# Layer 1 edge scores for shared spill chunks: computed once per chunk through diagonal products and kept in a PSUM ring over four banks

A Trainium2 kernel in raw Bass, reviewed for correctness before it was run.

## The reference

~~~python
import numpy as np
import jax
import jax.numpy as jnp
def _softmax(x, axis=-1):
    return jax.nn.softmax(x, axis=axis)
def _gelu(x):
    return jax.nn.gelu(x, approximate=True)
def _silu(x):
    return jax.nn.silu(x)
def _sigmoid(x):
    return jax.nn.sigmoid(x)
def _layernorm(x, axis=-1, eps=1e-05):
    m = jnp.mean(x, axis=axis, keepdims=True)
    v = jnp.var(x, axis=axis, keepdims=True)
    return (x - m) / jnp.sqrt(v + eps)
def _scatter_add(tgt, idx, src, axis=0):
    return tgt.at[idx].add(src)
def _segment_sum(src, seg, n):
    return jax.ops.segment_sum(src, seg, n)
kernel_name = 'mk_adj_preln_d2_adj_r2_7977ea'
def setup_inputs(seed: int=0):
    np.random.seed(seed)
    _w = jnp.asarray
    def _rec_inputs():
        import jax
        import jax.numpy as jnp
        _gk = jax.random.key(seed)
        x = -0.0005207 + 1.001 * jax.random.normal(jax.random.fold_in(_gk, 1), (8192, 128), jnp.float32)
        _a = jax.random.bernoulli(jax.random.fold_in(_gk, 2), 0.000976562, (8192, 8192))
        adj = _a.astype(jnp.int32)
        return (x, adj)
    x, adj = _rec_inputs()
    def _L0_gnn_setup():
        import jax, jax.numpy as jnp
        import numpy as np
        N, D, H = (4096, 128, 128)
        KEEP_RATIO = 0.5
        TEMP = 1.0
        COS_EPS = 0.0001
        NEG = -9000000000000000.0
        def _cos_normalize(x):
            n = jnp.linalg.norm(x, axis=-1, keepdims=True)
            return x / jnp.maximum(n, COS_EPS)
        key = jax.random.key(seed)
        k1, k2, k3, k4 = jax.random.split(key, 4)
        features = jax.random.normal(k1, (N, D), dtype=jnp.float32)
        adj = jax.random.randint(k2, (N, N), 0, 2, dtype=jnp.int32)
        Wq = jax.random.normal(k3, (H, D), dtype=jnp.float32) * 0.001
        Wk = jax.random.normal(k4, (H, D), dtype=jnp.float32) * 0.001
        return {'features': features, 'adj': adj, 'Wq': Wq, 'Wk': Wk}
    _L0_gnn_all = _L0_gnn_setup()
    _L0_gnn_in = {k: v for k, v in _L0_gnn_all.items() if k in ('Wq', 'Wk')}
    del _L0_gnn_all
    def _L1_gnn_setup():
        import jax, jax.numpy as jnp
        import numpy as np
        N = 4096
        D_IN = 128
        D_OUT = 128
        NEG_INF = -9000000000000000.0
        key = jax.random.key(seed)
        k1, k2, k3, k4 = jax.random.split(key, 4)
        node_features = jax.random.normal(k1, (N, D_IN), dtype=jnp.float32)
        adjacency_matrix = jax.random.randint(k2, (N, N), 0, 2, dtype=jnp.int32)
        W = jax.random.normal(k3, (D_OUT, D_IN), dtype=jnp.float32) / np.sqrt(D_IN)
        b_W = jnp.zeros((D_OUT,), dtype=jnp.float32)
        a_vec = jax.random.normal(k4, (2 * D_OUT,), dtype=jnp.float32) / np.sqrt(2 * D_OUT)
        b_a = jnp.zeros((1,), dtype=jnp.float32)
        return {'node_features': node_features, 'adjacency_matrix': adjacency_matrix, 'W': W, 'b_W': b_W, 'a_vec': a_vec, 'b_a': b_a}
    _L1_gnn_all = _L1_gnn_setup()
    _L1_gnn_in = {k: v for k, v in _L1_gnn_all.items() if k in ('W', 'b_W', 'a_vec', 'b_a')}
    del _L1_gnn_all
    return {'x': x, 'adj': adj, 'L0_gnn_Wq': _L0_gnn_in['Wq'], 'L0_gnn_Wk': _L0_gnn_in['Wk'], 'L1_gnn_W': _L1_gnn_in['W'], 'L1_gnn_b_W': _L1_gnn_in['b_W'], 'L1_gnn_a_vec': _L1_gnn_in['a_vec'], 'L1_gnn_b_a': _L1_gnn_in['b_a']}
def reference(x, adj, L0_gnn_Wq, L0_gnn_Wk, L1_gnn_W, L1_gnn_b_W, L1_gnn_a_vec, L1_gnn_b_a):
    import jax
    import jax.numpy as jnp
    def _L0_gnn_ref(features, adj, Wq, Wk):
        import jax, jax.numpy as jnp
        import numpy as np
        N, D, H = (4096, 128, 128)
        KEEP_RATIO = 0.5
        TEMP = 1.0
        COS_EPS = 0.0001
        NEG = -9000000000000000.0
        def _cos_normalize(x):
            n = jnp.linalg.norm(x, axis=-1, keepdims=True)
            return x / jnp.maximum(n, COS_EPS)
        Qn = _cos_normalize(features @ Wq.T)
        Kn = _cos_normalize(features @ Wk.T)
        raw_att = Kn @ Qn.T
        att = jnp.where(adj > 0, raw_att, NEG) * TEMP
        att = jax.nn.softmax(att, axis=1)
        prop_fea = att @ features
        adj_mask = (jnp.sum(adj, axis=1) > 0).astype(features.dtype)[:, None]
        prop_fea = adj_mask * prop_fea + (1.0 - adj_mask) * features
        return (1.0 - KEEP_RATIO) * prop_fea + KEEP_RATIO * features
    def _L1_gnn_ref(node_features, adjacency_matrix, W, b_W, a_vec, b_a):
        import jax, jax.numpy as jnp
        import numpy as np
        N = 4096
        D_IN = 128
        D_OUT = 128
        NEG_INF = -9000000000000000.0
        h = node_features @ W.T + b_W
        a1, a2 = (a_vec[:D_OUT], a_vec[D_OUT:])
        e = (h @ a1)[:, None] + (h @ a2)[None, :] + b_a[0]
        e = jnp.where(e > 0, e, 0.2 * e)
        scores = jnp.where(adjacency_matrix > 0, e, jnp.float32(NEG_INF))
        attention = jax.nn.softmax(scores, axis=1)
        h_prime = attention @ h
        return h_prime
    h = jnp.maximum(_layernorm(x, axis=-1), 0.0)
    x = x + _L0_gnn_ref(h, adj, L0_gnn_Wq, L0_gnn_Wk)
    h = jnp.maximum(_layernorm(x, axis=-1), 0.0)
    x = x + _L1_gnn_ref(h, adj, L1_gnn_W, L1_gnn_b_W, L1_gnn_a_vec, L1_gnn_b_a)
    return x
_drawn_inputs = setup_inputs
def setup_inputs(seed=0):
    import zlib
    import numpy as np
    out = dict(_drawn_inputs(seed))
    spreads = {'L1_gnn_b_W': (0.0, 0.1)}
    factors = {}
    for name, (base, spread) in spreads.items():
        noise = np.random.default_rng([zlib.crc32(name.encode()), seed]).standard_normal(out[name].shape)
        drawn = base * np.exp(spread * noise) if base else spread * noise
        out[name] = jnp.asarray(drawn.astype(out[name].dtype))
    for name, factor in factors.items():
        out[name] = (out[name] * factor).astype(out[name].dtype)
    return out
~~~

## The kernel before

This version passed the check below.

Parts that the change does not touch are left out, as marked.

~~~python
import concourse.bass as bass
from concourse import mybir
from contextlib import ExitStack
class Chain:
    def __init__(self, eng, sem):
        self.eng, self.sem, self.at, self.n = eng, sem, 0, 0
    def __call__(self, instruction):
        self.n += 1
        instruction.then_inc(self.sem, 1)
        self.eng.wait_ge(self.sem, self.at + self.n)
    def add(self, instruction):
        self.n += 1
        instruction.then_inc(self.sem, 1)
        return self.n
    def wait(self, n):
        self.eng.wait_ge(self.sem, self.at + n)
    def loop(self, i, first, per):
        self.start, self.first, self.per = self.at + self.n, first, per
        self.at, self.n = self.start + (i - first) * per, 0
    def ended(self, end):
        assert self.n == self.per, (self.n, self.per)
        self.at, self.n = self.start + (end - self.first) * self.per, 0
# ... lines 23 to 32 left out
def adjacency_layers(nc, x, adj, wq, wk, w, b_w, a_vec, b_a, out):
    fp32, fp16, bf16, i32, fp8 = mybir.dt.float32, mybir.dt.float16, mybir.dt.bfloat16, mybir.dt.int32, mybir.dt.float8e4
    ALU, ACT, AX = mybir.AluOpType, mybir.ActivationFunctionType, mybir.AxisListType
    N, D = x.shape
    P = 128
    T = N // P
    PAIRS = T // 2
    TB = 4
    NB = T // TB
    BITS, POS = 16, 8
    WORDS = N // BITS
    HALF = WORDS // 2
    TOP = 16
    ROUNDS = 3
# ... lines 47 to 49 left out
    S, K = 24, 5
    QT, C = 8, 27
    NQ = T // QT
    SPAN = ((0, 4), (2, 8), (5, 11), (8, 14), (12, 18), (15, 21), (18, 24), (21, 27))
    GIVEN = (range(0, 4), range(4, 8), range(8, 11), range(11, 14), range(14, 18), range(18, 21), range(21, 24), range(24, 27))
    SETS = ((range(0, 2), range(2, 4)), (range(4, 6), range(6, 8)), (range(8, 11),), (range(11, 14),),
            (range(14, 16), range(16, 18)), (range(18, 21),), (range(21, 24),), (range(24, 27),))
    MOST, WIDE = 4, 6 * P
    SLOTS = K + MOST
    PAIRED = [(end - first) for first, end in SPAN]
    AT1, MASKS1 = 8, 10
    GR1, CR1 = 7, 28
    RN, ONE = D, D + 1
    ROW = D + 2
    CODE, ID, OFF, REC = D, D + S, D + S + 1, D + S + 2
    EPS, COS_EPS, LEAK, KEEP = 1e-5, 1e-4, 0.2, 0.5
    FAR = 1e38
    OUT = float(1 << 113)
    DENSE_FAR = 3e38
    RING, PIECE_BITS = 6, 4
    PIECE, PIECES = PIECE_BITS * WORDS, BITS // PIECE_BITS
    GR, CR, HR, DR = 5, 20, 8, 3
    LEAD = 3
    AHEAD = 2 * LEAD
    tab0 = nc.dram_tensor("tab0", (N + 1, ROW), fp32).ap()
    tab1 = nc.dram_tensor("tab1", (N + 1, ROW), fp32).ap()
    kp_tab = nc.dram_tensor("kp_tab", (N, D), fp32).ap()
# ... lines 77 to 88 left out
    with ctx:
        def sb(name, shape, dt=fp32):
            return ctx.enter_context(nc.sbuf_tensor(name, shape, dt))
        def sem(name):
            return ctx.enter_context(nc.semaphore(name))
# ... lines 94 to 117 left out
        A_W = RING * PIECE + T * REC + (GR * K + CR) * ROW + CR * REC
# ... lines 119 to 127 left out
        G = [take(K * ROW).rearrange("p (s c) -> p s c", s=K) for _ in range(GR)]
# ... lines 129 to 142 left out
        W = [[Wc[:, c, :] for c in range(6)],
             [*(Wc[:, c, :] for c in range(6, 9)), *(proj[:, c * D:(c + 1) * D] for c in range(3))]]
        meanb = Wc[:, 0, :]
        R = [sb(f"R{p}", [P, WIDE]) for p in range(2)]
# ... lines 147 to 159 left out
        FLAT = 4 * TOP
# ... lines 161 to 170 left out
        ps = [ctx.enter_context(nc.psum_tensor(f"ps{i}", [P, 512], fp32))[:, :] for i in range(8)]
        keys_ps = ps[0:2]
        pv_ps, E_ps, second_ps, off_ps = ps[2:4], ps[4:6], ps[6], ps[7]
        off0_ps = ps[2]
        def spread(a, n):
            return a.unsqueeze(2).to_broadcast([P, a.shape[1], n])
        def repeat(a, n):
            return a.unsqueeze(1).to_broadcast([P, n, a.shape[1]])
        s_w, s_const, s_cpool, s_cdve = sem("weights_loaded"), sem("constants_made"), sem("pool_chain"), sem("const_chain")
# ... lines 180 to 208 left out
        def constants_gpsimd(pool):
            link = Chain(pool, s_cpool)
            link(nc.gpsimd.memset(ident[:, :], 0.0))
            nc.gpsimd.affine_select(out=ident[:, :], in_=ident[:, :], compare_op=ALU.not_equal,
                                    fill=1.0, base=0, pattern=[[-1, P]], channel_multiplier=1).then_inc(s_const, 1)
            nc.gpsimd.memset(column[:, :], 1.0).then_inc(s_const, 1)
            nc.gpsimd.memset(ones16[:, :], 1.0).then_inc(s_const, 1)
            nc.gpsimd.iota(word_at[:, :], [[0, 2], [1, HALF]], base=0, channel_multiplier=0,
                           allow_small_or_imprecise_dtypes=True).then_inc(s_const, 1)
            link(nc.gpsimd.memset(below[:, :], 0.0))
            nc.gpsimd.affine_select(out=below[:, :], in_=below[:, :], compare_op=ALU.is_ge,
                                    fill=1.0, base=0, pattern=[[-1, P]], channel_multiplier=1).then_inc(s_const, 1)
            nc.gpsimd.iota(iota[:, :], [[1, WIDE]], base=0, channel_multiplier=0,
                           allow_small_or_imprecise_dtypes=True).then_inc(s_const, 1)
            nc.gpsimd.iota(slot_at[:, :], [[1, S]], base=0, channel_multiplier=0,
                           allow_small_or_imprecise_dtypes=True).then_inc(s_const, 1)
            nc.gpsimd.iota(edge_at[:, :], [[P, C]], base=K, channel_multiplier=1,
                           allow_small_or_imprecise_dtypes=True).then_inc(s_const, 1)
            nc.gpsimd.iota(code0[:, :, :, :], [[0, 2], [HALF, 2], [0, TOP]], base=1 - EXP0 * WORDS,
                           channel_multiplier=0, allow_small_or_imprecise_dtypes=True).then_inc(s_const, 1)
            nc.gpsimd.iota(own_code[:, :], [[TB * P, NB], [1, TB]], base=1, channel_multiplier=TB,
                           allow_small_or_imprecise_dtypes=True).then_inc(s_const, 1)
            nc.gpsimd.iota(owner[:, :, ID], [[0, PAIRS], [P, 2]], base=0, channel_multiplier=1,
                           allow_small_or_imprecise_dtypes=True).then_inc(s_const, 1)
        CONSTANTS = 11
        def weights_tensor(pe):
            pe.wait_ge(s_const, 2)
            pe.wait_ge(s_w, 128)
            nc.tensor.transpose(ps[3][:, 0:D], wraw[:, 0:D], ident[:, :])
            nc.tensor.transpose(ps[3][:, D:2 * D], wraw[:, D:2 * D], ident[:, :])
            nc.tensor.matmul(ps[3][:, 2 * D:3 * D], wraw[:, D:2 * D], wraw[:, 0:D], start=True, stop=True).then_inc(s_wt, 1)
            nc.tensor.transpose(ps[7][:, 0:D], wraw[:, 2 * D:3 * D], ident[:, :])
            nc.tensor.matmul(ps[7][:, D:D + 2], wraw[:, 2 * D:3 * D], avec[:, :], start=True, stop=True)
            nc.tensor.matmul(ps[7][:, 2 * D:3 * D], column[0:1, 0:1].to_broadcast([1, P]), brow[0:1, 0:D], start=True, stop=True)
            pe.wait_ge(s_asum, 1)
            nc.tensor.matmul(ps[7][:, 3 * D:3 * D + 1], bcol[:, 0:1].to_broadcast([P, P]), asum[:, :], start=True, stop=False)
            nc.tensor.matmul(ps[7][:, 3 * D:3 * D + 1], column[0:1, 0:1].to_broadcast([1, P]), brow[0:1, D:D + 1], start=False,
                             stop=True).then_inc(s_wt, 1)
        def constants_vector(dve, link):
            link.add(nc.vector.memset(eps[:, :], EPS))
# ... lines 249 to 260 left out
            for b in range(BITS):
                nc.vector.tensor_scalar(fold[:, b, :], ident[:, :], float(1 << (POS + b + ONE8)), None,
                                        ALU.mult).then_inc(s_cdve, 1)
        MADE = 2 + HR + 2 + QT + BITS
# ... lines 265 to 275 left out
        COPIED = 5
        class Second:
# ... lines 278 to 317 left out
            def tensor_tr(self, pe, i):
# ... lines 319 to 321 left out
                for p in range(2):
                    last = nc.tensor.transpose(second_ps[:, p * D:(p + 1) * D], h2[:, p, :], ident[:, :])
                last.then_inc(self.tr, 1)
            def scalar_hT(self, act, i):
# ... lines 326 to 330 left out
            def tensor_pr(self, pe, i):
                pe.wait_ge(self.hT, i + 1)
                for p in range(2):
                    last = nc.tensor.matmul(second_ps[:, p * 256:p * 256 + ROW], hT2[:, p * D:(p + 1) * D], wa[:, :],
                                            start=True, stop=True)
                last.then_inc(self.pr, 1)
            def scalar_rows(self, act, i):
# ... lines 338 to 348 left out
        s_var, s_dev, s_n2, s_nrm = sem("t0_variances"), sem("t0_deviations"), sem("t0_norms2"), sem("t0_norms")
        s_ln, s_h, s_tr, s_hT = sem("t0_stats"), sem("t0_h"), sem("t0_transposed"), sem("t0_hT")
        s_qk, s_k, s_sq, s_rows, s_kp = sem("t0_qk"), sem("t0_k"), sem("t0_squares"), sem("t0_rows"), sem("t0_keys")
        s_tst, s_kc, s_res0 = [sem(f"t0_stored_{p}") for p in range(HR)], sem("t0_keys_copied"), sem("t0_residuals")
        s_free, s_n, s_off = sem("keys_free"), sem("spill_counts"), sem("spill_offsets")
        s_took = sem("spill_offsets_taken")
        s_R, s_E, s_Eev, s_idx = sem("owner_mask"), sem("owner_rows"), sem("owner_rows_copied"), sem("shared_idx_written")
        s_own, s_last = sem("own_idx_written"), sem("last_own_gathered")
        s_g = [[sem(f"{tag}_gathered_{q}") for q in range(GR)] for tag in ("own", "spill")]
        s_prod, s_red, s_ex = sem("l0_products"), sem("l0_scores"), sem("l0_weights")
        s_dg, s_W, s_pv, s_fin = sem("l0_diag"), sem("l0_spill_weights"), sem("l0_weighted"), sem("l0_finished")
        s_ch0, s_flagT, s_flag, s_miss = sem("l0_chain"), sem("flag_transposed"), sem("flag_set"), sem("flag_columns")
        second = Second("second", block_rows_of)
        pos[0] = 0
        R1 = [take(WIDE) for _ in range(4)]
        mask = [take(WIDE // 2).bitcast(bf16) for _ in range(MASKS1)]
        sc = [take(K + WIDE) for _ in range(2)]
        WT = [take(WIDE).rearrange("p (s c) -> p s c", c=P) for _ in range(2)]
        outb = [take(D) for _ in range(4)]
        assert pos[0] <= RING * PIECE
        pos[0] = g_at
        GO = [take(K * ROW).rearrange("p (s c) -> p s c", s=K) for _ in range(GR1)]
        GS = take(CR1 * ROW).rearrange("p (s c) -> p s c", s=CR1)
        rest = [h2[:, p, :] for p in range(2)]
        ends = cand[:, :, :, :].rearrange("p a r s -> p (a r s)")[:, 0:T].rearrange("p (q u) -> p q u", u=QT)
        assert pos[0] - g_at <= (GR * K + CR) * ROW + CR * REC
        negm, share = sb("negm", [P, 2]), sb("share", [P, 2])
        T_ps, WT_ps, out_ps = (ps[0], ps[7]), ps[2:4], ps[4:6]
        mean_ps = ps[5]
        s_taken = sem("l1_edge_scores_taken")
        s_hm, s_mean, s_ch1 = sem("mean_h"), sem("mean_row"), sem("l1_chain")
        s_R1 = sem("l1_owner_mask")
        s_go = [*s_g[0], *s_g[1][0:GR1 - GR]]
        go_before = [16 * K * len(range(q, T, GR)) for q in range(GR)]
        go_before[(T - 1) % GR] -= 16 * (K - 3)
        go_before += [16 * sum(len(GIVEN[t % QT]) for t in range(q, T, GR)) for q in range(GR)]
        s_gs = [sem(f"l1_spill_gathered_{u}") for u in range(QT)]
        s_T, s_sc, s_ex1, s_tr1 = sem("l1_edge_scores"), sem("l1_scores"), sem("l1_exp"), sem("l1_weights_transposed")
        s_WT, s_dg1, s_pv1, s_rows1 = sem("l1_spill_weights"), sem("l1_diag"), sem("l1_weighted"), sem("l1_rows")
        s_out = [sem(f"l1_stored_{q}") for q in range(4)]
        def span(t):
            first, end = SPAN[t % QT]
            return first, end - first
        def runs(t):
            g, n = C * (t // QT) + GIVEN[t % QT][0], len(GIVEN[t % QT])
            a = min(n, CR - g % CR)
            return [(0, a, g % CR)] + ([(a, n, 0)] if a < n else [])
        def shared(t, c):
            v = t if c in GIVEN[t % QT] else t - 1
            return v, K + c - GIVEN[v % QT][0], (C * (t // QT) + c) % CR
        def paired(t):
            return sum(PAIRED) * (t // QT) + sum(PAIRED[0:t % QT])
        def sets(t):
            return sum(map(len, SETS)) * (t // QT) + sum(map(len, SETS[0:t % QT]))
        def made(t):
            return 2 * t + sum(len(runs(v)) for v in range(t))
        def red(t):
            return K * t + C * (t // QT) + GIVEN[t % QT][0]
        def spilled(t):
            return 16 * sum(len(GIVEN[v % QT]) for v in range(t % GR, t + 1, GR))
        def masks1_scalar(act, t):
            first, n = span(t)
            r, m = R1[t % 4][:, 0:n * P], mask[t % MASKS1][:, 0:n * P]
            if t >= MASKS1:
                act.wait_ge(s_taken, 2 * (t - MASKS1 + 1))
            nc.scalar.activation(r, iota[:, 0:n * P], ACT.Abs, bias=middle[:, t:t + 1]).then_inc(s_R1, 1)
            act.wait_ge(s_R1, 2 * t + 1)
            nc.scalar.activation(m, r, ACT.Relu, bias=reach[:, t:t + 1], scale=OUT).then_inc(s_R1, 1)
        def lists_sync(sp):
            for t in range(T):
                sp.wait_ge(s_rows1, t + 1)
                sp.dma_start(out_b[t // TB, t % TB], outb[t % 4]).then_inc(s_out[t % 4], 16)
            for q in range(4):
                sp.wait_ge(s_out[q], 16 * (T // 4))
        def lists_gpsimd(pool):
            second.all_stored(pool)
            for t in range(T):
                (h, u), q = divmod(t, QT), t % GR1
                if t >= GR1:
                    pool.wait_ge(s_pv1, t - GR1 + 1)
                for c in GIVEN[u]:
                    pool.indirect_dma_start(
                        out=GS[:, (C * h + c) % CR1, :], out_offset=None, in_=tab1,
                        in_offset=bass.IndirectOffsetOnAxis(ap=idx_shared[:, h, c:c + 1], axis=0),
                        bounds_check=None).then_inc(s_gs[u], 16)
                for s in range(K):
                    pool.indirect_dma_start(
                        out=GO[q][:, s, :], out_offset=None, in_=tab1,
                        in_offset=bass.IndirectOffsetOnAxis(ap=idx_own[:, t, s:s + 1], axis=0),
                        bounds_check=None).then_inc(s_go[q], 16)
        def lists_tensor(pe):
            pe.wait_ge(s_hm, 1)
            nc.tensor.matmul(mean_ps[:, 0:D], hmean[:, 0:1].to_broadcast([P, P]), wa[:, 0:D], start=True,
                             stop=True).then_inc(s_mean, 1)
            def edge_scores(t):
                (h, u), (first, n) = divmod(t, QT), span(t)
                pe.wait_ge(s_gs[u], 16 * len(GIVEN[u]) * (h + 1))
                if t >= 1:
                    pe.wait_ge(s_taken, 2 * t)
                for c in range(n):
                    last = nc.tensor.matmul(T_ps[c // 4][:, c % 4 * P:(c % 4 + 1) * P],
                                            GS[:, (C * h + first + c) % CR1, D:D + 1].to_broadcast([P, P]), ident[:, :],
                                            start=True, stop=True)
                last.then_inc(s_T, 1)
            def transposes(t):
                p, (first, n) = t % 2, span(t)
                pe.wait_ge(s_ex1, t + 1)
                if t >= 1:
                    pe.wait_ge(s_WT, 2 * t)
                for c in range(n):
                    last = nc.tensor.transpose(WT_ps[c // 4][:, c % 4 * P:(c % 4 + 1) * P],
                                               sc[p][:, K + c * P:K + (c + 1) * P], ident[:, :])
                last.then_inc(s_tr1, 1)
            def weighted(t):
                p, q, h, (first, n) = t % 2, t % GR1, t // QT, span(t)
                pe.wait_ge(s_dg1, t + 1)
                pe.wait_ge(s_WT, 2 * t + 2)
                if t >= 2:
                    pe.wait_ge(s_rows1, t - 1)
                for s in range(K + n):
                    lhs = diag[p][:, s, :] if s < K else WT[p][:, s - K, :]
                    rhs = GO[q][:, s, :] if s < K else GS[:, (C * h + first + s - K) % CR1, :]
                    last = nc.tensor.matmul(out_ps[p][:, 0:ROW], lhs, rhs, start=s == 0, stop=s == K + n - 1)
                last.then_inc(s_pv1, 1)
            edge_scores(0)
            edge_scores(1)
            for t in range(T):
                transposes(t)
                if t + 2 < T:
                    edge_scores(t + 2)
                weighted(t)
        def lists_scalar(act):
            def copy_weights(t):
                p, (first, n) = t % 2, span(t)
                act.wait_ge(s_tr1, t + 1)
                if t >= 2:
                    act.wait_ge(s_pv1, t - 1)
                for b in range(2):
                    m = min(n - 4 * b, 4)
                    if m > 0:
                        last = nc.scalar.copy(WT[p][:, 4 * b:4 * b + m, :],
                                              WT_ps[b][:, 0:m * P].rearrange("p (s c) -> p s c", s=m))
                        last.then_inc(s_WT, 1 if n > 4 else 2)
            def own_weights(t):
                p, (first, n) = t % 2, span(t)
                act.wait_ge(s_sc, t + 1)
                nc.scalar.activation(sc[p][:, 0:K + n * P], sc[p][:, 0:K + n * P], ACT.Exp,
                                     bias=negm[:, p:p + 1]).then_inc(s_ex1, 1)
                act.wait_ge(s_ex1, t + 1)
                if t >= 2:
                    act.wait_ge(s_pv1, t - 1)
                for s in range(K):
                    last = nc.scalar.activation(diag[p][:, s, :], ident[:, :], ACT.Copy, scale=sc[p][:, s:s + 1])
                last.then_inc(s_dg1, 1)
            for t in range(AT1):
                masks1_scalar(act, t)
            for t in range(T + 1):
                if t >= 1:
                    copy_weights(t - 1)
                if t < T:
                    own_weights(t)
                if t + AT1 < T:
                    masks1_scalar(act, t + AT1)
        def lists_vector(dve):
            link = Chain(dve, s_ch1)
            def finish(t):
                p = t % 2
                link(nc.vector.scalar_tensor_tensor(out=rest[p], in0=meanb[:, :], scalar=none_all[:, t:t + 1],
                                                    in1=res[:, t, :], op0=ALU.mult, op1=ALU.add))
                link.add(nc.vector.tensor_tensor(rest[p], rest[p], bias[:, :], ALU.add))
                dve.wait_ge(s_pv1, t + 1)
                d = share[:, p:p + 1]
                link(nc.vector.tensor_scalar(d, out_ps[p][:, ONE:ONE + 1], none_all[:, t:t + 1], None, ALU.add))
                link(nc.vector.reciprocal(d, d))
                link(nc.vector.tensor_tensor(d, d, some_all[:, t:t + 1], ALU.mult))
                if t >= 4:
                    dve.wait_ge(s_out[t % 4], 16 * (t // 4))
                nc.vector.scalar_tensor_tensor(out=outb[t % 4], in0=out_ps[p][:, 0:D], scalar=d, in1=rest[p],
                                               op0=ALU.mult, op1=ALU.add).then_inc(s_rows1, 1)
            dve.wait_ge(second.hT, PAIRS)
            nc.vector.tensor_reduce(hmean[:, :], hsum[:, :], AX.X, ALU.add).then_inc(s_hm, 1)
            dve.wait_ge(s_mean, 1)
            link(nc.vector.tensor_scalar(meanb[:, :], mean_ps[:, 0:D], 1.0 / N, None, ALU.mult))
            for t in range(T):
                p, q, (first, n) = t % 2, t % GR1, span(t)
                s1 = s1_all[:, t:t + 1]
                m = mask[t % MASKS1]
                dve.wait_ge(s_T, t + 1)
                dve.wait_ge(s_R1, 2 * t + 2)
                if t >= 2:
                    dve.wait_ge(s_tr1, t - 1)
                    dve.wait_ge(s_dg1, t - 1)
                link.wait(link.n)
                for b in range(2):
                    w = min(n - 4 * b, 4) * P
                    if w > 0:
                        a = K + 4 * b * P
                        last = nc.vector.scalar_tensor_tensor(out=sc[p][:, a:a + w], in0=T_ps[b][:, 0:w], scalar=s1,
                                                              in1=m[:, 4 * b * P:4 * b * P + w], op0=ALU.add, op1=ALU.subtract)
                        last.then_inc(s_taken, 1 if n > 4 else 2)
                dve.wait_ge(s_taken, 2 * t + 2)
                dve.wait_ge(s_go[q], go_before[q] + 16 * K * (t // GR1 + 1))
                link(nc.vector.tensor_scalar(sc[p][:, 0:K], GO[q][:, 0:K, D], s1, None, ALU.add))
                whole = sc[p][:, 0:K + n * P]
                link(nc.vector.scalar_tensor_tensor(out=whole, in0=whole, scalar=LEAK, in1=whole, op0=ALU.mult,
                                                    op1=ALU.max))
                link(nc.vector.tensor_reduce(negm[:, p:p + 1], whole, AX.X, ALU.max))
                nc.vector.tensor_scalar(negm[:, p:p + 1], negm[:, p:p + 1], -1.0, None, ALU.mult).then_inc(s_sc, 1)
                if t >= 2:
                    finish(t - 2)
            finish(T - 2)
            finish(T - 1)
        pos[0] = 0
        wide = take(N)
        e_d = take(N)
        adj_d = e_d.bitcast(i32)
        e_t = e_d.rearrange("p (t c) -> p t c", t=T)
        feat = take(T * ROW).rearrange("p (t c) -> p t c", t=T)
        e_c, pT = [take(512) for _ in range(2)], [take(512) for _ in range(2)]
        kT, own_d, out_d = take(D), take(D), take(D)
        CH = N // 512
        NL = 8
        class Dense:
            def __init__(self, tag, over):
                self.over = over
                self.feat, self.row = sem(f"{tag}_feat"), sem(f"{tag}_row")
                self.wide_ps, self.wide, self.adj = sem(f"{tag}_wide_ps"), sem(f"{tag}_wide"), sem(f"{tag}_adj")
                if over:
                    self.stored = sem(f"{tag}_stored")
                else:
                    self.x, self.own, self.kept = sem(f"{tag}_x"), sem(f"{tag}_own"), sem(f"{tag}_keys_kept")
                    self.k_ps, self.kT = sem(f"{tag}_k_ps"), sem(f"{tag}_kT")
                self.scores, self.exp, self.masked = sem(f"{tag}_scores"), sem(f"{tag}_exp"), sem(f"{tag}_masked")
                self.blocks, self.blocks_sb, self.summed = sem(f"{tag}_blocks"), sem(f"{tag}_blocks_sb"), sem(f"{tag}_summed")
                self.rows, self.chain = sem(f"{tag}_rows"), sem(f"{tag}_chain")
            def sync(self, sp):
                tab = tab1 if self.over else tab0
                if not self.over:
                    for b in range(NB):
# ... lines 588 to 594 left out
                if self.over:
                    sp.dma_start(e_d[0:1, :], tab1[1:N + 1, D:D + 1].rearrange("n o -> o n"),
                                 allow_slow_non_contiguous=True).then_inc(self.row, 16)
                sp.wait_ge(self.wide, CH)
                kp_t = kp_tab.rearrange("(t p) c -> t p c", p=P)
                def tile(t, first):
# ... lines 601 to 603 left out
                    if self.over:
                        sp.wait_ge(self.rows, t + 1)
                        sp.dma_start(out_t[bass.ds(t, 1)].rearrange("o p c -> (o p) c"), out_d).then_inc(self.stored, 16)
                    else:
                        sp.dma_start(own_d, kp_t[bass.ds(t, 1)].rearrange("o p c -> (o p) c")).then_inc(self.own, 16)
                peel(sp, None, 0, T, tile)
# ... lines 610 to 612 left out
            def tensor(self, pe):
                pe.wait_ge(self.row, 16 if self.over else NL)
                for c in range(CH):
                    if c >= 2:
                        pe.wait_ge(self.wide, c - 1)
                    if self.over:
                        last = nc.tensor.matmul(ps[c % 2], column[0:1, 0:1].to_broadcast([1, P]), e_d[0:1, c * 512:(c + 1) * 512], start=True, stop=True)
                    else:
                        for s in range(4):
                            last = nc.tensor.transpose(ps[c % 2][:, s * P:(s + 1) * P], e_t[:, 4 * c + s, :], ident[:, :])
                    last.then_inc(self.wide_ps, 1)
                pe.wait_ge(self.wide, CH)
                pe.wait_ge(self.feat, 16 * NL)
                def tile(t, first):
                    if not self.over:
                        pe.wait_ge(self.own, 16 * (t + 1))
                        nc.tensor.transpose(ps[7][:, 0:P], own_d, ident[:, :]).then_inc(self.k_ps, 1)
                        pe.wait_ge(self.kT, t + 1)
                        for c in range(CH):
                            if not first or c >= 4:
                                pe.wait_ge(self.exp, CH * t + c - 3)
                            nc.tensor.matmul(ps[c % 4], kT, wide[:, c * 512:(c + 1) * 512], start=True,
                                             stop=True).then_inc(self.scores, 1)
                    if not first:
                        pe.wait_ge(self.rows, t)
# ... lines 638 to 643 left out
                    for c in range(CH):
                        pe.wait_ge(self.masked, t + 1 if self.over else CH * t + c + 1)
                        for s in range(4):
                            a = c * 512 + s * P
                            last = nc.tensor.transpose(ps[4 + c % 2][:, s * P:(s + 1) * P], e_d[:, a:a + P], ident[:, :])
                        last.then_inc(self.blocks, 1)
                        if c >= 1:
# ... lines 651 to 654 left out
            def scalar(self, act):
                def tile(t, first):
                    if self.over:
                        act.wait_ge(self.scores, t + 1)
                        nc.scalar.activation(e_d, e_d, ACT.Exp, bias=st[:, 1:2], accum_out=st[:, 4:5]).then_inc(self.masked, 1)
                    else:
                        for c in range(CH):
                            act.wait_ge(self.scores, CH * t + c + 1)
                            if not first or c >= 2:
                                act.wait_ge(self.masked, CH * t + c - 1)
                            nc.scalar.activation(e_c[c % 2], ps[c % 4], ACT.Exp).then_inc(self.exp, 1)
                    for c in range(CH):
                        act.wait_ge(self.blocks, CH * t + c + 1)
                        if not first or c >= 2:
                            act.wait_ge(self.summed, CH * t + c - 1)
                        nc.scalar.copy(pT[c % 2], ps[4 + c % 2]).then_inc(self.blocks_sb, 1)
                peel(act, None, 0, T, tile)
                act.wait_ge(self.rows, T)
            def vector(self, dve):
                link = Chain(dve, self.chain)
                if not self.over:
                    dve.wait_ge(self.feat, 16 * NL)
                    for b in range(NL):
                        eight = slice(8 * b, 8 * b + 8)
                        nc.vector.tensor_tensor(e_t[:, eight, :], feat[:, eight, 0:D], spread(feat[:, eight, RN], D),
                                                ALU.mult).then_inc(self.row, 1)
                for c in range(CH):
# ... lines 682 to 687 left out
                def row(a, t):
                    return a[:, bass.ds(t, 1), 0:D].rearrange("p o c -> p (o c)")
                def first_layer(t, first):
                    dve.wait_ge(self.k_ps, t + 1)
# ... lines 692 to 708 left out
                def second_layer(t, first):
                    s1 = s1_all[:, bass.ds(t, 1)]
                    dve.wait_ge(self.adj, 16 * (t + 1))
                    link(nc.vector.tensor_scalar(e_d, adj_d, -1.0, DENSE_FAR, ALU.add, ALU.mult))
                    link(nc.vector.tensor_tensor(e_d, e_d, wide, ALU.add))
                    link(nc.vector.tensor_scalar(e_d, e_d, s1, None, ALU.add))
                    link(nc.vector.scalar_tensor_tensor(out=e_d, in0=e_d, scalar=LEAK, in1=e_d, op0=ALU.mult, op1=ALU.max))
                    link(nc.vector.tensor_reduce(top_s, e_d, AX.X, ALU.max))
# ... lines 717 to 767 left out
        LAGS = ((12, 8), (24, 7), (36, 6), (48, 5), (T, 4))
# ... lines 769 to 779 left out
        with nc.Block() as block:
# ... lines 781 to 789 left out
            def _(pool):
                def residuals(b):
# ... lines 792 to 794 left out
                    rk = rnorm[b % 4][:, :].rearrange("p (s a) -> p s a", a=2)[:, :, 1]
                    nc.gpsimd.tensor_tensor(owner[:, four, 0:D], owner[:, four, 0:D], spread(rk, D), ALU.mult).then_inc(s_kp, 1)
                    nc.gpsimd.tensor_tensor(res[:, four, :], res[:, four, :], hst[b % HR][:, :, 0:D], ALU.add).then_inc(s_res0, 1)
                constants_gpsimd(pool)
# ... lines 799 to 829 left out
            def _(pe):
# ... lines 831 to 868 left out
                def offsets(to, i):
# ... lines 870 to 872 left out
                    nc.tensor.matmul(to, column[:, 0:1].to_broadcast([P, P]), spilled_to[:, q, u:u + 2],
                                     start=False, stop=True).then_inc(s_off, 1)
                def owners(t):
                    v = t + (t % QT < QT - 1)
# ... lines 877 to 955 left out
                pe.wait_ge(s_miss, 1)
                nc.tensor.matmul(keys_ps[0][0:1, 0:P], st[:, 4:5], ident[:, :], start=True, stop=True).then_inc(s_flagT, 1)
                weighted(T - 4)
                second.tensor_pr(pe, PAIRS - 5)
# ... lines 960 to 1161 left out
            def _(dve):
# ... lines 1163 to 1211 left out
                def decode(i):
# ... lines 1213 to 1220 left out
                    for r in range(ROUNDS):
# ... lines 1222 to 1227 left out
                        if r < ROUNDS - 1:
                            link.wait(bit)
                            sub = link.add(nc.vector.tensor_tensor(left[r + 1], left[r], tbit[r][:, :].bitcast(fp32),
                                                                   ALU.subtract))
                        link.wait(max(shift, place))
                        link.add(nc.vector.scalar_tensor_tensor(out=cand[:, :, r, :], in0=expo[r][:, :, :],
                                                                scalar=float(WORDS), in1=wpos[:, :, :],
# ... lines 1235 to 1239 left out
                def compact(i):
# ... lines 1241 to 1265 left out
                    nc.vector.tensor_scalar(idx_own[:, two, :], owner[:, two, CODE:CODE + K], 0.0, None,
                                            ALU.max).then_inc(s_own, 1)
                    dve.wait_ge(s_n, i + 1)
                    if u + 2 < QT:
# ... lines 1270 to 1274 left out
                def offsets(of, i):
                    two = slice(2 * i, 2 * i + 2)
                    dve.wait_ge(s_off, i + 1)
                    link(nc.vector.tensor_copy(owner[:, two, OFF], of))
                    nc.vector.tensor_tensor(middle[:, two], middle[:, two], of, ALU.subtract).then_inc(s_took, 1)
                def select(t):
                    h = t // QT
# ... lines 1282 to 1292 left out
                    c = GIVEN[t % QT][0]
                    nc.vector.tensor_reduce(idx_shared[:, h, c:c + n], hit[:, 0:n, :], AX.X, ALU.max).then_inc(s_idx, 1)
                def own_products(t):
                    p, q = t % 2, t % GR
# ... lines 1297 to 1357 left out
                for t in range(-1, T):
# ... lines 1359 to 1383 left out
                    if t == T - 2:
# ... lines 1385 to 1399 left out
                        for c, bound in enumerate((float(HALF) - 1, 0.0, 0.0)):
                            link(nc.vector.tensor_scalar(checks[:, c:c + 1], st[:, c:c + 1], bound, None, ALU.is_gt))
                        nc.vector.tensor_reduce(st[:, 4:5], checks[:, :], AX.X, ALU.max).then_inc(s_miss, 1)
                        link.add(nc.vector.tensor_scalar(none_all[:, :], cnt_all[:, :], 0.0, None, ALU.is_equal))
                        link(nc.vector.tensor_scalar(some_all[:, :], cnt_all[:, :], 0.0, None, ALU.is_gt))
                def last_own_products(t, first, end, landed, n):
                    dve.wait_ge(landed, n)
                    nc.vector.tensor_tensor(prod[t % 2][:, first:end, :], G[t % GR][:, first:end, 0:D],
                                            repeat(owner[:, t, 0:D], end - first), ALU.mult).then_inc(s_prod, 1)
                second.vector_stats(dve, link, PAIRS - 4)
                spill_weights(T - 3)
# ... lines 1411 to 1423 left out
                dve.wait_ge(s_flagT, 1)
                nc.vector.tensor_reduce(flag[:, :], keys_ps[0][0:1, 0:P], AX.X, ALU.max).then_inc(s_flag, 1)
                second.vector_stats(dve, link, PAIRS - 1)
                either(dve, rows_vector, lists_vector)
_INS = ['x', 'adj', 'L0_gnn_Wq', 'L0_gnn_Wk', 'L1_gnn_W', 'L1_gnn_b_W', 'L1_gnn_a_vec', 'L1_gnn_b_a']
_OUTS = [((8192, 128), 'float32')]
def kernel(**inputs):
# ... lines 1431 to 1436 left out
    for name in _INS:
        a = _np.ascontiguousarray(inputs[name])
        arrays[f"in_{name}_dram"] = a
        args.append(nc.dram_tensor(f"in_{name}_dram", a.shape, _mybir.dt.from_np(a.dtype), kind="ExternalInput").ap())
    for i, (shape, dtype) in enumerate(_OUTS):
        dt = _mybir.dt.from_np(_np.dtype(dtype))
        args.append(nc.dram_tensor(f"out_{i}_dram", shape, dt, kind="ExternalOutput").ap())
# ... lines 1444 to 1447 left out
~~~

## The change

Neighbouring tiles share spill chunks, and until now every tile rebuilt the broadcast edge scores of its whole span, one narrow matmul per chunk. The change computes each chunk once. VectorE spreads the gathered score column onto diagonals in the idle layer 0 `prod` buffers, and one wide matmul with a ones matrix broadcasts up to four chunks at a time. The results stay in a ring of 16 chunk slots over four PSUM banks. Each tile reads its window of that ring, and new counters (`taken`, `spreads`, `readers_before`) replace the fixed two counts per tile.

~~~diff
--- before.py
+++ after.py
@@ -372,11 +372,12 @@
         rest = [h2[:, p, :] for p in range(2)]
         ends = cand[:, :, :, :].rearrange("p a r s -> p (a r s)")[:, 0:T].rearrange("p (q u) -> p q u", u=QT)
         assert pos[0] - g_at <= (GR * K + CR) * ROW + CR * REC
         negm, share = sb("negm", [P, 2]), sb("share", [P, 2])
-        T_ps, WT_ps, out_ps = (ps[0], ps[7]), ps[2:4], ps[4:6]
+        T_ps, WT_ps, out_ps = (ps[0], ps[1], ps[6], ps[7]), ps[2:4], ps[4:6]
+        on_diag = [prod[p][:, 0:MOST, :] for p in range(2)]
         mean_ps = ps[5]
-        s_taken = sem("l1_edge_scores_taken")
+        s_taken, s_spread = sem("l1_edge_scores_taken"), sem("l1_edge_scores_on_diagonals")
         s_hm, s_mean, s_ch1 = sem("mean_h"), sem("mean_row"), sem("l1_chain")
         s_R1 = sem("l1_owner_mask")
         s_go = [*s_g[0], *s_g[1][0:GR1 - GR]]
         go_before = [16 * K * len(range(q, T, GR)) for q in range(GR)]
@@ -405,13 +406,42 @@
         def red(t):
             return K * t + C * (t // QT) + GIVEN[t % QT][0]
         def spilled(t):
             return 16 * sum(len(GIVEN[v % QT]) for v in range(t % GR, t + 1, GR))
+        def chunk(t, c):
+            return C * (t // QT) + c
+        def window(t):
+            (first, n), out = span(t), []
+            for a in range(n):
+                bank, at = divmod(chunk(t, first + a) % (4 * len(T_ps)), 4)
+                if a == 0 or at == 0:
+                    out.append([a, a + 1, bank, at])
+                out[-1][1] = a + 1
+            return out
+        def given(t):
+            (first, n), new = span(t), len(GIVEN[t % QT])
+            out = []
+            for a, b, bank, at in window(t):
+                skip = max(n - new - a, 0)
+                if a + skip < b:
+                    out.append((a + skip - (n - new), b - (n - new), bank, at + skip))
+            return out
+        def taken(t):
+            return sum(len(window(v)) for v in range(t))
+        def on_ring(t):
+            e, n = chunk(t, GIVEN[t % QT][0]) % CR1, len(GIVEN[t % QT])
+            a = min(n, CR1 - e)
+            return [(0, a, e)] + ([(a, n, 0)] if a < n else [])
+        def spreads(t):
+            return sum(len(on_ring(v)) for v in range(t))
+        def readers_before(t):
+            last = chunk(t, GIVEN[t % QT][-1]) - 4 * len(T_ps)
+            return sum(chunk(v, span(v)[0]) <= last for v in range(t))
         def masks1_scalar(act, t):
             first, n = span(t)
             r, m = R1[t % 4][:, 0:n * P], mask[t % MASKS1][:, 0:n * P]
             if t >= MASKS1:
-                act.wait_ge(s_taken, 2 * (t - MASKS1 + 1))
+                act.wait_ge(s_taken, taken(t - MASKS1 + 1))
             nc.scalar.activation(r, iota[:, 0:n * P], ACT.Abs, bias=middle[:, t:t + 1]).then_inc(s_R1, 1)
             act.wait_ge(s_R1, 2 * t + 1)
             nc.scalar.activation(m, r, ACT.Relu, bias=reach[:, t:t + 1], scale=OUT).then_inc(s_R1, 1)
         def lists_sync(sp):
@@ -440,16 +470,14 @@
             pe.wait_ge(s_hm, 1)
             nc.tensor.matmul(mean_ps[:, 0:D], hmean[:, 0:1].to_broadcast([P, P]), wa[:, 0:D], start=True,
                              stop=True).then_inc(s_mean, 1)
             def edge_scores(t):
-                (h, u), (first, n) = divmod(t, QT), span(t)
-                pe.wait_ge(s_gs[u], 16 * len(GIVEN[u]) * (h + 1))
-                if t >= 1:
-                    pe.wait_ge(s_taken, 2 * t)
-                for c in range(n):
-                    last = nc.tensor.matmul(T_ps[c // 4][:, c % 4 * P:(c % 4 + 1) * P],
-                                            GS[:, (C * h + first + c) % CR1, D:D + 1].to_broadcast([P, P]), ident[:, :],
-                                            start=True, stop=True)
+                if readers_before(t):
+                    pe.wait_ge(s_taken, taken(readers_before(t)))
+                pe.wait_ge(s_spread, spreads(t + 1))
+                for a, b, bank, at in given(t):
+                    last = nc.tensor.matmul(T_ps[bank][:, at * P:(at + b - a) * P], column[:, 0:1].to_broadcast([P, P]),
+                                            on_diag[t % 2][:, a:b, :], start=True, stop=True)
                 last.then_inc(s_T, 1)
             def transposes(t):
                 p, (first, n) = t % 2, span(t)
                 pe.wait_ge(s_ex1, t + 1)
@@ -510,8 +538,14 @@
                 if t + AT1 < T:
                     masks1_scalar(act, t + AT1)
         def lists_vector(dve):
             link = Chain(dve, s_ch1)
+            def spread_scores(t):
+                h, u = divmod(t, QT)
+                dve.wait_ge(s_gs[u], 16 * len(GIVEN[u]) * (h + 1))
+                for a, b, e in on_ring(t):
+                    nc.vector.tensor_tensor(on_diag[t % 2][:, a:b, :], repeat(ident[:, :], b - a),
+                                            spread(GS[:, e:e + b - a, D], P), ALU.mult).then_inc(s_spread, 1)
             def finish(t):
                 p = t % 2
                 link(nc.vector.scalar_tensor_tensor(out=rest[p], in0=meanb[:, :], scalar=none_all[:, t:t + 1],
                                                     in1=res[:, t, :], op0=ALU.mult, op1=ALU.add))
@@ -528,8 +562,10 @@
             dve.wait_ge(second.hT, PAIRS)
             nc.vector.tensor_reduce(hmean[:, :], hsum[:, :], AX.X, ALU.add).then_inc(s_hm, 1)
             dve.wait_ge(s_mean, 1)
             link(nc.vector.tensor_scalar(meanb[:, :], mean_ps[:, 0:D], 1.0 / N, None, ALU.mult))
+            spread_scores(0)
+            spread_scores(1)
             for t in range(T):
                 p, q, (first, n) = t % 2, t % GR1, span(t)
                 s1 = s1_all[:, t:t + 1]
                 m = mask[t % MASKS1]
@@ -538,16 +574,13 @@
                 if t >= 2:
                     dve.wait_ge(s_tr1, t - 1)
                     dve.wait_ge(s_dg1, t - 1)
                 link.wait(link.n)
-                for b in range(2):
-                    w = min(n - 4 * b, 4) * P
-                    if w > 0:
-                        a = K + 4 * b * P
-                        last = nc.vector.scalar_tensor_tensor(out=sc[p][:, a:a + w], in0=T_ps[b][:, 0:w], scalar=s1,
-                                                              in1=m[:, 4 * b * P:4 * b * P + w], op0=ALU.add, op1=ALU.subtract)
-                        last.then_inc(s_taken, 1 if n > 4 else 2)
-                dve.wait_ge(s_taken, 2 * t + 2)
+                for a, b, bank, at in window(t):
+                    nc.vector.scalar_tensor_tensor(out=sc[p][:, K + a * P:K + b * P], in0=T_ps[bank][:, at * P:(at + b - a) * P],
+                                                   scalar=s1, in1=m[:, a * P:b * P], op0=ALU.add,
+                                                   op1=ALU.subtract).then_inc(s_taken, 1)
+                dve.wait_ge(s_taken, taken(t + 1))
                 dve.wait_ge(s_go[q], go_before[q] + 16 * K * (t // GR1 + 1))
                 link(nc.vector.tensor_scalar(sc[p][:, 0:K], GO[q][:, 0:K, D], s1, None, ALU.add))
                 whole = sc[p][:, 0:K + n * P]
                 link(nc.vector.scalar_tensor_tensor(out=whole, in0=whole, scalar=LEAK, in1=whole, op0=ALU.mult,
@@ -555,8 +588,10 @@
                 link(nc.vector.tensor_reduce(negm[:, p:p + 1], whole, AX.X, ALU.max))
                 nc.vector.tensor_scalar(negm[:, p:p + 1], negm[:, p:p + 1], -1.0, None, ALU.mult).then_inc(s_sc, 1)
                 if t >= 2:
                     finish(t - 2)
+                if t + 2 < T:
+                    spread_scores(t + 2)
             finish(T - 2)
             finish(T - 1)
         pos[0] = 0
         wide = take(N)
~~~

## The check

The check is the build for the chip, then a run in the instruction-level simulator with its race detector on. The run must end, and the outputs must be finite and agree with the reference within bounds. The ways it can end:

A. it passes
B. a data race: two accesses to the same memory (SBUF, PSUM or DRAM) that nothing orders, a PSUM bank conflict among them
C. a semaphore race: a wait that different increments can meet, or an increment or clear that is not ordered with a wait and can change what the wait sees
D. deadlock or hang: instructions wait on each other for ever, whether the build finds the cycle, the simulator stops, or the run times out
E. NaN or inf turns up in an output or on the way
F. wrong values: finite, but they differ from the reference by more than the check allows
G. a read of memory that was never written or still holds another tile's data, or an access out of bounds
H. the build refuses the kernel: no space, an operand or instruction that the hardware rules do not allow, or a check of the builder such as low-precision accumulation
I. the chip stops the program with an error

## The review, before the run

T = 64, and the spans have 4 or 6 chunks, of which 3 or 4 are new per tile.

**Index arithmetic: safe.** `SPAN` and `GIVEN` end at the same chunk for every u, so `n - new` is 0, 2, 3, 3, 2, 3, 3, 3. Each older chunk of a span was given by tile t-1. `window` splits at every fourth slot, so no matmul or read crosses a bank, and each matmul has at most 512 columns.

**`on_diag`: safe.** `spread_scores(t + 2)` overwrites the half that `edge_scores(t)` read. VectorE has already passed the `s_T` wait for t+1 in iteration t. The layer 0 readers of `prod` finish before `second.hT` reaches PAIRS and before any layer 1 gather. That `prod` is fp32 is inferred from lines not shown.

**`GS`: safe.** TensorE no longer waits on `s_gs`, but VectorE does, and `pe.wait_ge(s_spread, spreads(t + 1))` carries the order. Pool reuses slots only after `s_pv1`, which follows those reads.

**Counts: safe.** `s_spread` gets one increment per `on_ring` piece and `s_taken` one per window piece. TensorE, VectorE and ScalarE use the same helper sums.

**Deadlock: none found.** `edge_scores(t+2)` needs `spread_scores(t+2)`, issued at the end of VectorE iteration t. That needs `finish(t-2)`, hence `weighted(t-2)`, which needs nothing later. The gather for t+2 needs only `s_pv1 >= t-4`.

**Old users of ps[1] and ps[6]: safe.** `second_ps` is read before the rows are stored. `second.all_stored(pool)`, then `s_gs`, then `s_spread` order that before the new writes.

**Numerics and written bits: safe.** A ones matrix times a diagonal gives the same single-term sum as before. `start=True` clears bits over the bank but not data, and nothing accumulates in these banks.

**Build: small doubt.** The matmul has a 3-D moving operand `on_diag[t % 2][:, a:b, :]` and a 2-D output of equal size. The operand should be contiguous.

**PSUM ring at bank level: not closed.** This place deserves the least trust. `readers_before` protects slots: it waits only for tiles that read the chunk 16 places back. Four slots share one bank, and a tile's new chunks often begin in the bank where the previous tile's window ends.

- Tile 2 spans chunks 5 to 10. `window(2)` reads 5–7 from bank 1 and 8–10 from `T_ps[2]`, which is ps[6].
- Tile 3 is given chunks 11, 12, 13. `edge_scores(3)` writes chunk 11 to slot 3 of ps[6], and 12 and 13 to ps[7].
- TensorE issues `edge_scores(3)` after `transposes(1)`. `readers_before(3)` has last = 13 - 16 < 0, so there is no `s_taken` wait. The `s_spread` wait is met by `spread_scores(3)`, the last VectorE work of iteration 1.
- VectorE then enters iteration 2 and waits for `s_T >= 3`, `s_R1 >= 6`, `s_tr1 >= 1` and `s_dg1 >= 1`. None of these implies that `edge_scores(3)` is finished. TensorE has no wait that implies `window(2)` was read.

So a TensorE write and a VectorE read of the same bank, on all partitions, are unordered. Both are released by about the same event, so overlap is likely. The pattern recurs: `window(3)` ends in bank 3 at chunk 13 while `edge_scores(4)` writes 14 and 15 there. It recurs wherever a span's global end is not a multiple of 4.

The Trainium skill's page "PSUM — Partial Sum Buffer" says that two engines on one bank and quadrant collide even at disjoint columns, and that guards must go by bank. The old code did so: `pe.wait_ge(s_taken, 2 * t)` held every write until all earlier windows were read. A wait on `taken(t)` whenever the banks meet would restore it.

The remaining hope for a pass is a detector that compares only bytes, since the slots themselves are disjoint.

Chances: A 24%, B 62%, C 2%, D 3%, E 1%, F 2%, G 1%, H 4%, I 1%.
Forecast: B.

## The result

The version failed with a data race.

~~~text
PsumBankConflict: PSUM bank conflict (core 0): PE WRITE(ps6) and the earlier DVE READ(ps6) both use PSUM bank 6, partitions 0-31, and nothing orders them: the earlier instruction is DVE instruction #3180 and engine PE is only synchronized with DVE instructions through #3178. Two engines may not access one 2048-byte PSUM bank within the same 32-partition quadrant at the same time, reads included and whether or not their bytes overlap (here partitions 0-127 on DVE and 0-127 on PE): the bank is one single-ported RAM per partition and the hardware does not arbitrate. On trn2 the NEFF runs to completion and NRT reports TRAINIUM_NC_ERROR_TYPE_PSUM_COLLISION (NRT_EXEC_COMPLETED_WITH_ERR, code 1004), a colliding read can return corrupted data and a colliding Activation or DVE write is mostly dropped; measured for every pairing of a PE write, an Activation read or write and a DVE read or write in one block, clean across quadrants and across banks. Order the two with a semaphore wait, or put them on different banks. (neuron-cc's scheduler fences such pairs, in a pass concourse does not run; Tile serializes the accesses to each PSUM bank.)
Prior Instruction I-22388 : DVE TensorScalarPtr out=[dt.float32@arena_set+7301:[[31074, 128], [1, 384]]] in=[dt.float32@ps6_set:[[512, 128], [1, 384]], dt.float32@s1_all_set+2:[[64, 128], [1, 1]], dt.bfloat16@arena_set+8064:[[62148, 128], [1, 384]]] op0=AluOpType.add reverse0=False op1=AluOpType.subtract reverse1=False apply_transpose=False is_tensor_scalar_addr=False is_scalar_tensor_tensor=True is_tensor_tensor_scan=False negate_second_output=False  update:S[l1_edge_scores_taken]++1
Current Instruction I-9096 :  PE Matmult wait:S[l1_edge_scores_on_diagonals]>=4 out=[dt.float32@ps6_set+384:[[512, 128], [1, 128]]] in=[dt.float32@prod1_set:[[1152, 128], [1, 128]], dt.float32@column_set:[[1, 128], [0, 128]]] start_tensor_calc=True stop_tensor_calc=True tile_size=(128, 128) tile_position=(0, 0) 
~~~

## The repair

A later version passed the same check. Against the failing version:

~~~diff
--- before.py
+++ after.py
@@ -401,47 +401,30 @@
             return sum(PAIRED) * (t // QT) + sum(PAIRED[0:t % QT])
         def sets(t):
             return sum(map(len, SETS)) * (t // QT) + sum(map(len, SETS[0:t % QT]))
         def made(t):
             return 2 * t + sum(len(runs(v)) for v in range(t))
         def red(t):
             return K * t + C * (t // QT) + GIVEN[t % QT][0]
         def spilled(t):
             return 16 * sum(len(GIVEN[v % QT]) for v in range(t % GR, t + 1, GR))
-        def chunk(t, c):
-            return C * (t // QT) + c
         def window(t):
-            (first, n), out = span(t), []
-            for a in range(n):
-                bank, at = divmod(chunk(t, first + a) % (4 * len(T_ps)), 4)
-                if a == 0 or at == 0:
-                    out.append([a, a + 1, bank, at])
-                out[-1][1] = a + 1
-            return out
-        def given(t):
-            (first, n), new = span(t), len(GIVEN[t % QT])
-            out = []
-            for a, b, bank, at in window(t):
-                skip = max(n - new - a, 0)
-                if a + skip < b:
-                    out.append((a + skip - (n - new), b - (n - new), bank, at + skip))
-            return out
+            (first, n), g = span(t), GIVEN[t % QT]
+            tail = g[0] - first
+            return ([(0, tail, (t - 1) % 4, first - GIVEN[(t - 1) % QT][0])] if tail else []) + [(tail, n, t % 4, 0)]
         def taken(t):
             return sum(len(window(v)) for v in range(t))
         def on_ring(t):
-            e, n = chunk(t, GIVEN[t % QT][0]) % CR1, len(GIVEN[t % QT])
+            e, n = (C * (t // QT) + GIVEN[t % QT][0]) % CR1, len(GIVEN[t % QT])
             a = min(n, CR1 - e)
             return [(0, a, e)] + ([(a, n, 0)] if a < n else [])
         def spreads(t):
             return sum(len(on_ring(v)) for v in range(t))
-        def readers_before(t):
-            last = chunk(t, GIVEN[t % QT][-1]) - 4 * len(T_ps)
-            return sum(chunk(v, span(v)[0]) <= last for v in range(t))
         def masks1_scalar(act, t):
             first, n = span(t)
             r, m = R1[t % 4][:, 0:n * P], mask[t % MASKS1][:, 0:n * P]
             if t >= MASKS1:
                 act.wait_ge(s_taken, taken(t - MASKS1 + 1))
             nc.scalar.activation(r, iota[:, 0:n * P], ACT.Abs, bias=middle[:, t:t + 1]).then_inc(s_R1, 1)
             act.wait_ge(s_R1, 2 * t + 1)
             nc.scalar.activation(m, r, ACT.Relu, bias=reach[:, t:t + 1], scale=OUT).then_inc(s_R1, 1)
         def lists_sync(sp):
@@ -465,24 +448,24 @@
                     pool.indirect_dma_start(
                         out=GO[q][:, s, :], out_offset=None, in_=tab1,
                         in_offset=bass.IndirectOffsetOnAxis(ap=idx_own[:, t, s:s + 1], axis=0),
                         bounds_check=None).then_inc(s_go[q], 16)
         def lists_tensor(pe):
             pe.wait_ge(s_hm, 1)
             nc.tensor.matmul(mean_ps[:, 0:D], hmean[:, 0:1].to_broadcast([P, P]), wa[:, 0:D], start=True,
                              stop=True).then_inc(s_mean, 1)
             def edge_scores(t):
-                if readers_before(t):
-                    pe.wait_ge(s_taken, taken(readers_before(t)))
+                n = len(GIVEN[t % QT])
+                if t >= 4:
+                    pe.wait_ge(s_taken, taken(t - 2))
                 pe.wait_ge(s_spread, spreads(t + 1))
-                for a, b, bank, at in given(t):
-                    last = nc.tensor.matmul(T_ps[bank][:, at * P:(at + b - a) * P], column[:, 0:1].to_broadcast([P, P]),
-                                            on_diag[t % 2][:, a:b, :], start=True, stop=True)
+                last = nc.tensor.matmul(T_ps[t % 4][:, 0:n * P], column[:, 0:1].to_broadcast([P, P]),
+                                        on_diag[t % 2][:, 0:n, :], start=True, stop=True)
                 last.then_inc(s_T, 1)
             def transposes(t):
                 p, (first, n) = t % 2, span(t)
                 pe.wait_ge(s_ex1, t + 1)
                 if t >= 1:
                     pe.wait_ge(s_WT, 2 * t)
                 for c in range(n):
                     last = nc.tensor.transpose(WT_ps[c // 4][:, c % 4 * P:(c % 4 + 1) * P],
                                                sc[p][:, K + c * P:K + (c + 1) * P], ident[:, :])
~~~

## Which parts matter

Each of these was run through the same check:

- only the part of the repair at lines 431 to 431 (from `e, n = chunk(t, GIVEN[t % QT][0]) % CR1, len(GIVEN[t % QT])`) of the failing version: failed with a data race, as before
- only the part of the repair at lines 474 to 479 (from `if readers_before(t):`) of the failing version: failed with a data race, as before
- the repair without its part at lines 410 to 427 (from `def chunk(t, c):`) of the failing version: failed with a data race, as before

## Why

**The fault.** The new ring is guarded slot by slot, but a PSUM bank holds four slots. `edge_scores(t)` takes its `s_taken` threshold from `readers_before(t)`. That helper compares with `last = chunk(t, GIVEN[t % QT][-1]) - 4 * len(T_ps)`, so it counts only tiles whose span starts at or before the chunk sixteen places back. It never asks whether the previous tile is still reading other slots of the bank about to be written.

**The two instructions.** Both can be counted out from the printed text.

- The VectorE read takes its scalar from `s1_all_set+2`, so it belongs to tile 2. Tile 2 spans chunks 5 to 10, and `window(2)` splits them into 5–7 on bank 1 and 8–10 on `T_ps[2]`, which is `ps[6]`. The second piece is three slots, the `[1, 384]` read of `ps6_set` in the message.
- The TensorE write waits for `S[l1_edge_scores_on_diagonals]>=4`. `on_ring` gives one piece for each of tiles 0 to 3, so `spreads(4)` is 4 and the matmul is in `edge_scores(3)`. Its operand in `prod1_set` fits an odd tile. Chunk 11 goes to slot 3 of the same bank, which is `ps6_set+384`.

**Why nothing orders them.** For t = 3, `last` is 13 - 16 = -3, no span starts that low, and `if readers_before(t):` skips the wait. What remains is `pe.wait_ge(s_spread, spreads(t + 1))`, met by `spread_scores(3)` at the end of VectorE's iteration 1. VectorE reads `window(2)` after that, in iteration 2. This fits the message that PE is synchronized with DVE through #3178 while the read is #3180.

Tile 3 is the first place it can happen. Tile 0 ends bank 0 exactly and tile 1 ends bank 1 exactly, so `edge_scores(1)` and `edge_scores(2)` each start a fresh bank.

**The repair.** It gives each tile a bank of its own. `edge_scores(t)` writes its 3 or 4 chunks to `T_ps[t % 4][:, 0:n * P]`. The new `window(t)` reads the older chunks from bank `(t - 1) % 4` and the new ones from bank `t % 4`.

Bank `t % 4` was last read by `window(t - 4)` and `window(t - 3)`. `pe.wait_ge(s_taken, taken(t - 2))` covers every window up to t - 3. The windows that this wait does not cover, t - 2 and t - 1, use only the other three banks. This is a cure: it separates or orders every pair in the ring by bank, while still letting TensorE run ahead.

**Which lines count.** The runs show that a data race remains with the `edge_scores` edit alone and with the line 431 edit alone. They also show that the repair fails without the new `window`. So in this layout moving the writes alone does not suffice: the placement of the reads has to change with them. The `edge_scores` edit alone moves the writes by tile while the reads keep the chunk ring.

The edit at line 431 computes the same `e` with `chunk` written out, so it has no effect on the fault. Deleting `readers_before` removes a helper that is no longer called. The new `window` without the new `edge_scores` was not run; by the text it would call the deleted `given`.

**Not settled.** The tool text of the part runs is not printed, so which pair each one reported is unknown. The failing run reports only one pair. By the code `edge_scores(4)` meets `window(3)` in bank 3 in the same way, but that was not run. Keeping the chunk ring and waiting for `taken(t)` before every write should also order the banks, at the cost of overlap; not run.

## On a chip

Yes, whenever the two accesses overlap in time, which nothing in the code prevents. The Trainium skill's page "PSUM — Partial Sum Buffer" reports that a TensorE write and a VectorE read of one bank and quadrant raise `PSUM_COLLISION` even at disjoint columns, that the run still ends, with status 1004, and that the colliding read mostly returns wrong data. The tool message agrees on the collision and the status, and says that a colliding read can return corrupted data; no chip run of this kernel is shown.

## The review in hindsight

The review was right, and it named the exact pair the tool reported: `window(2)` reading chunks 8–10 from `ps[6]` and `edge_scores(3)` writing chunk 11 there.

The deciding step was to separate slots from banks: "`readers_before` protects slots: it waits only for tiles that read the chunk 16 places back. Four slots share one bank". It then put numbers on tile 3, found `last` = 13 - 16 below zero, and checked each VectorE wait of iteration 2 for one that would imply the write was finished. It also saw that the deleted `pe.wait_ge(s_taken, 2 * t)` had given this order.

Its one remaining hope, a detector that compares only bytes, had little support: the page it cited counts a collision by bank and quadrant. Its proposed wait on `taken(t)` agrees with the code, though the later version that passed chose a different layout.

Two of its small doubts are closed by what came after. The message shows `prod1_set` as `dt.float32`, and the repaired version passed with the 3-D operand `on_diag[t % 2][:, 0:n, :]`.

## What to carry to other kernels

When a PSUM buffer becomes a ring of slots smaller than a bank, work out the waits for whole banks. Disjoint columns of one bank and quadrant do not protect a TensorE write from a VectorE read. Where a change replaces a blanket wait by a computed one, start with the first few trips and go on past the wrap of the ring, list the banks written and the banks still being read, and look for a bank in both lists. Rounding each producer's share up to a bank of its own can separate them, but the reuse of a bank still has to be ordered, and the reading and the writing side must move together.
